# Rework of the per-turn register decoding for the merge walk, with new table encoding and a basis-major layout for the pair products

A Trainium2 kernel in raw Bass, reviewed for correctness before it was run.

## The reference

~~~python
import numpy as np
import jax
import jax.numpy as jnp
def _softmax(x, axis=-1):
    return jax.nn.softmax(x, axis=axis)
def _gelu(x):
    return jax.nn.gelu(x, approximate=True)
def _silu(x):
    return jax.nn.silu(x)
def _sigmoid(x):
    return jax.nn.sigmoid(x)
def _layernorm(x, axis=-1, eps=1e-05):
    m = jnp.mean(x, axis=axis, keepdims=True)
    v = jnp.var(x, axis=axis, keepdims=True)
    return (x - m) / jnp.sqrt(v + eps)
def _scatter_add(tgt, idx, src, axis=0):
    return tgt.at[idx].add(src)
def _segment_sum(src, seg, n):
    return jax.ops.segment_sum(src, seg, n)
kernel_name = 'mk_gnn_preln_d2_gnn_r32_6dccae'
def setup_inputs(seed: int=0):
    np.random.seed(seed)
    _w = jnp.asarray
    def _rec_inputs():
        import jax
        import jax.numpy as jnp
        _gk = jax.random.key(seed)
        x = -0.0003713 + 1 * jax.random.normal(jax.random.fold_in(_gk, 1), (3125, 128), jnp.float32)
        src = jax.random.randint(jax.random.fold_in(_gk, 2), (50000,), 0, 3125, jnp.int32)
        dst = jnp.minimum((3125 * jax.random.uniform(jax.random.fold_in(_gk, 3), (50000,)) ** 2.0).astype(jnp.int32), 99999)
        _o = jnp.argsort(dst, stable=True)
        src = src[_o]
        dst = dst[_o]
        edge_type_64 = jax.random.randint(jax.random.fold_in(_gk, 13), (50000,), 0, 64, jnp.int32)
        edge_weight1 = jax.random.uniform(jax.random.fold_in(_gk, 14), (50000, 1), jnp.float32, 0.0, 0.999998)
        return (x, src, dst, edge_type_64, edge_weight1)
    x, src, dst, edge_type_64, edge_weight1 = _rec_inputs()
    def _L0_gnn_setup():
        import jax, jax.numpy as jnp
        import numpy as np
        NUM_LAYERS = 3
        key = jax.random.key(seed)
        k1, k2, k3, k4, k5, k6 = jax.random.split(key, 6)
        N, E, IN, H, OUT = (3125, 50000, 128, 64, 128)
        x = jax.random.normal(k1, (N, IN), dtype=jnp.float32)
        edge_index = jax.random.randint(k2, (2, E), 0, N, dtype=jnp.int64)
        W_in = jax.random.normal(k3, (IN, H), dtype=jnp.float32) / np.sqrt(IN)
        b_in = jax.random.normal(k4, (H,), dtype=jnp.float32) * 0.01
        W_out = jax.random.normal(k5, (H, OUT), dtype=jnp.float32) / np.sqrt(H)
        b_out = jax.random.normal(k6, (OUT,), dtype=jnp.float32) * 0.01
        return {'x': x, 'edge_index': edge_index, 'W_in': W_in, 'b_in': b_in, 'W_out': W_out, 'b_out': b_out}
    _L0_gnn_all = _L0_gnn_setup()
    _L0_gnn_in = {k: v for k, v in _L0_gnn_all.items() if k in ('W_in', 'b_in', 'W_out', 'b_out')}
    del _L0_gnn_all
    def _L1_gnn_setup():
        import jax, jax.numpy as jnp
        import numpy as np
        N, E, IN, OUT, R, B = (625, 20000, 128, 128, 64, 16)
        key = jax.random.key(seed)
        ks = jax.random.split(key, 9)
        xav_w = float(np.sqrt(2.0 / (IN + OUT)))
        xav_c = float(np.sqrt(2.0 / (R + B)))
        return {'x': jax.random.normal(ks[0], (N, IN), jnp.float32), 'weight': jax.random.normal(ks[1], (B, IN, OUT), jnp.float32) * xav_w, 'w_comp': jax.random.normal(ks[2], (R, B), jnp.float32) * xav_c, 'h_bias': jnp.zeros((OUT,), jnp.float32), 'loop_weight': jax.random.normal(ks[3], (IN, OUT), jnp.float32) * xav_w, 'norm': jax.random.uniform(ks[4], (E, 1), jnp.float32), 'src': jax.random.randint(ks[5], (E,), 0, N, jnp.int32), 'dst': jax.random.randint(ks[6], (E,), 0, N, jnp.int32), 'etypes': jax.random.randint(ks[7], (E,), 0, R, jnp.int32)}
    _L1_gnn_all = _L1_gnn_setup()
    _L1_gnn_in = {k: v for k, v in _L1_gnn_all.items() if k in ('weight', 'w_comp', 'h_bias', 'loop_weight')}
    del _L1_gnn_all
    return {'x': x, 'src': src, 'dst': dst, 'edge_type_64': edge_type_64, 'edge_weight1': edge_weight1, 'L0_gnn_W_in': _L0_gnn_in['W_in'], 'L0_gnn_b_in': _L0_gnn_in['b_in'], 'L0_gnn_W_out': _L0_gnn_in['W_out'], 'L0_gnn_b_out': _L0_gnn_in['b_out'], 'L1_gnn_weight': _L1_gnn_in['weight'], 'L1_gnn_w_comp': _L1_gnn_in['w_comp'], 'L1_gnn_h_bias': _L1_gnn_in['h_bias'], 'L1_gnn_loop_weight': _L1_gnn_in['loop_weight']}
def reference(x, src, dst, edge_type_64, edge_weight1, L0_gnn_W_in, L0_gnn_b_in, L0_gnn_W_out, L0_gnn_b_out, L1_gnn_weight, L1_gnn_w_comp, L1_gnn_h_bias, L1_gnn_loop_weight):
    import jax
    import jax.numpy as jnp
    def _L0_gnn_ref(x, edge_index, W_in, b_in, W_out, b_out):
        import jax, jax.numpy as jnp
        import numpy as np
        NUM_LAYERS = 3
        N = x.shape[0]
        row, col = (edge_index[0], edge_index[1])
        h = x @ W_in + b_in
        deg = jax.ops.segment_sum(jnp.ones(row.shape[0], dtype=h.dtype), row, num_segments=N)
        deg_inv_sqrt = jnp.where(deg > 0, jax.lax.rsqrt(jnp.maximum(deg, 1.0)) * jnp.where(deg > 0, 1.0, 0.0), 0.0)
        edge_weight = deg_inv_sqrt[row] * deg_inv_sqrt[col]
        acc = h
        cur = h
        for _ in range(NUM_LAYERS):
            msgs = cur[col] * edge_weight[:, None]
            cur = jax.ops.segment_sum(msgs, row, num_segments=N)
            acc = acc + cur
        final = acc / (NUM_LAYERS + 1)
        return final @ W_out + b_out
    def _L1_gnn_ref(x, weight, w_comp, h_bias, loop_weight, norm, src, dst, etypes):
        import jax, jax.numpy as jnp
        import numpy as np
        N, E, IN, OUT, R, B = (625, 20000, 128, 128, 64, 16)
        W_rel = jnp.einsum('rb,bio->rio', w_comp, weight)
        h_all = jnp.einsum('ni,rio->nro', x, W_rel)
        msg = h_all[src, etypes] * norm
        agg = jax.ops.segment_sum(msg, dst, num_segments=x.shape[0])
        out = agg + h_bias + x @ loop_weight
        return jax.nn.relu(out)
    edge_index = jnp.stack([src, dst])
    h = jnp.maximum(_layernorm(x, axis=-1), 0.0)
    x = x + _L0_gnn_ref(h, edge_index, L0_gnn_W_in, L0_gnn_b_in, L0_gnn_W_out, L0_gnn_b_out)
    h = jnp.maximum(_layernorm(x, axis=-1), 0.0)
    x = x + _L1_gnn_ref(h, L1_gnn_weight, L1_gnn_w_comp, L1_gnn_h_bias, L1_gnn_loop_weight, edge_weight1, src, dst, edge_type_64)
    return x
_drawn_inputs = setup_inputs
def setup_inputs(seed=0):
    import zlib
    import numpy as np
    out = dict(_drawn_inputs(seed))
    spreads = {'L1_gnn_h_bias': (0.0, 0.1)}
    factors = {'L0_gnn_b_in': 4.105, 'L0_gnn_b_out': 4.963}
    for name, (base, spread) in spreads.items():
        noise = np.random.default_rng([zlib.crc32(name.encode()), seed]).standard_normal(out[name].shape)
        drawn = base * np.exp(spread * noise) if base else spread * noise
        out[name] = jnp.asarray(drawn.astype(out[name].dtype))
    for name, factor in factors.items():
        out[name] = (out[name] * factor).astype(out[name].dtype)
    return out
~~~

## The kernel before

This version passed the check below.

Parts that the change does not touch are left out, as marked.

~~~python
from contextlib import ExitStack
import numpy as np
import concourse.bass as bass
from concourse import mybir
F32 = mybir.dt.float32
BF16 = mybir.dt.bfloat16
I32 = mybir.dt.int32
I16 = mybir.dt.int16
U16 = mybir.dt.uint16
ALU = mybir.AluOpType
ACT = mybir.ActivationFunctionType
AX = mybir.AxisListType
ds = bass.ds
P = 128
N = 3125
E = 50000
FEAT = 128
HID = 64
BASES = 16
TYPES = 64
LAYERS = 3
EPS = 1e-5
NG = -(-N // P)
NPAD = NG * P
NT = -(-E // P)
TAIL = E - (NT - 1) * P
TC = -(-NT // P)
WIN = 16
WPG = P // WIN
NW = NG * WPG
HI = P // WIN
LO = NPAD // HI
S = NT + NW - 1
U = 10
TURNS = S // U
HALF = S // 2
RING = 4
FAR = 4095
FIELDS = 5
CCH = 8
COEF_MM, COEF_COPY = 6, 7
CHALF = CCH * P // 2
CBUF = 4
GCH = 16
CHUNKS = 4
GRING = CHUNKS * GCH
BATCH = 5
STARTS = (0, 5, 10, 15, 19, 23, NG)
NB = len(STARTS) - 1
SIZES = tuple(hi - lo for lo, hi in zip(STARTS, STARTS[1:]))
assert all(n % 2 == 0 or n == BATCH for n in SIZES)
PC0 = 11
CT_TURNS = -(-NT // CCH)
H_TURNS = -(-NG // 4)
PART = 3 * HID
BASE = 10
MASK = (1 << BASE) - 1
BLOCK = 256
assert max(S, NW, NT) <= MASK and NW % RING == 0
AT = 320
OUT_PARTS = tuple((max(g - 4, 3), g) for g in range(NG, 3, -4)) + ((0, 3),)
SLOT = 256
DIV, DIV_SHIFT = 5243, 21
assert N * DIV < 1 << 24 and all(n * DIV >> DIV_SHIFT == n // LO for n in range(N))
class Turn:
    def __init__(self, engine, name):
        self.engine = engine
        self.word, self.rest, self.twice, self.total, self.lap, self.turned, self.low = (
            engine.alloc_register(f"{name}_{what}")
            for what in ("word", "rest", "twice", "total", "lap", "turned", "low"))
        self.counts = [engine.alloc_register(f"{name}_count{i}") for i in range(2)]
    def start(self, top):
        self.engine.reg_alu(self.total, self.word, BASE, ALU.logical_shift_right)
        return self.value(top)
    def advance(self, top):
        self.engine.reg_alu(self.rest, self.word, 1, ALU.logical_shift_right)
        self.engine.reg_alu(self.twice, self.rest, 2, ALU.mult)
        self.engine.reg_alu(self.total, self.total, self.word, ALU.add)
        self.engine.reg_alu(self.total, self.total, self.twice, ALU.subtract)
        self.word, self.rest = self.rest, self.word
        return self.value(top)
    def value(self, top):
        self.counts.reverse()
        self.engine.reg_alu(self.counts[0], self.total, 1, ALU.max)
        return self.engine.snap(self.counts[0], min_val=1, max_val=top)
    def ring(self, n, before=0):
        at = self.counts[before]
        self.engine.reg_alu(self.lap, at, n.bit_length() - 1, ALU.logical_shift_right)
        self.engine.reg_alu(self.turned, self.lap, n, ALU.mult)
        self.engine.reg_alu(self.low, at, self.turned, ALU.subtract)
        return self.engine.snap(self.low, min_val=0, max_val=n - 1)
def tiles_view(flat, c0, c1):
    return flat[c0 * P * P:c1 * P * P].rearrange("(c t e) -> t c e", t=P, e=P)
def build(nc, x, src, dst, etype, norm, W_in, b_in, W_out, b_out, weight, w_comp, h_bias, loop_w, out):
    assert TURNS * U == S
    ctx = ExitStack()
    with ctx:
        def sb(name, shape, dt):
            return ctx.enter_context(nc.sbuf_tensor(name, shape, dt))
        def sem(name):
            return ctx.enter_context(nc.semaphore(name))
        coef_dram = nc.dram_tensor("coef_dram", (P, CT_TURNS * CCH * BASES), F32, kind="Internal").ap()
        x2_dram = nc.dram_tensor("x2_dram", (NPAD, FEAT), F32, kind="Internal").ap()
        h2_dram = nc.dram_tensor("h2_dram", (NPAD, FEAT), F32, kind="Internal").ap()
        CT = sb("CT", [P, NG, NPAD], BF16)
        u0 = sb("u0", [P, NG, PART], BF16)
        ohbuf = sb("ohbuf", [P, U * (P + LO)], BF16)
        acc = sb("acc", [P, NG, HID], F32)
        stage = sb("stage", [P, RING, LO], BF16)
        keys = sb("keys", [P, 2 * S], F32)
        keyP, loP = keys[:, 0:S], keys[:, S:2 * S]
        dlP = sb("dlP", [P, S], F32)
        src_col = sb("src_col", [P, NT], I32)
        iota16 = sb("iota16", [P, LO], I16)
        ident = sb("ident", [P, P], F32)
        ones_bf = sb("ones_bf", [P, P], BF16)
        zeros = sb("zeros", [P, LO], F32)
        dis = sb("dis", [P, NG], F32)
        small = sb("small", [P, 5, NG], F32)
        typ = sb("typ", [P, 1], F32)
        norm_col = sb("norm_col", [P, NT + 1], F32)
        wc_sb = sb("wc_sb", [P, 2, BASES], F32)
        coef_out = sb("coef_out", [P, 2, CCH * BASES], F32)
        idx_st = sb("idx_st", [P, CHUNKS, GCH], I32)
        tab_count = sb("tab_count", [1, TURNS], I32)
        tab_sum = sb("tab_sum", [1, TURNS, 2], I32)
        tab_pair = sb("tab_pair", [1, TURNS], I32)
        tab_end = sb("tab_end", [1, NW // 2], I32)
        tab_back = sb("tab_back", [1, NW // 2], I32)
        tab_tile = sb("tab_tile", [1, NT], U16)
        weights = sb("weights", [1, 2, U], F32)
        ohA = ohbuf[:, 0:U * P].rearrange("p (u k) -> p u k", u=U)
        ohB = ohbuf[:, U * P:].rearrange("p (u k) -> p u k", u=U)
# ... lines 134 to 136 left out
        ps = ctx.enter_context(nc.psum_tensor("ps", [P, 8, 512], F32))
# ... lines 138 to 194 left out
        at2 = [0]
        def carve2(n):
            at2[0] += n
            assert at2[0] <= after.shape[1]
# ... lines 199 to 201 left out
        coef = coef_flat.rearrange("p (t b) -> p t b", b=BASES)
        wrel = carve2(BASES * FEAT).rearrange("p (b o) -> p b o", b=BASES)
        loopw = carve2(FEAT)
        hb = carve2(1)
        x2 = carve2(NG * FEAT).rearrange("p (g f) -> p g f", g=NG)
        h2 = carve2(NG * FEAT).rearrange("p (g f) -> p g f", g=NG)
        relu_out = carve2(NPAD)
        h2T = carve2(NPAD)
        gpair = carve2(U * FEAT).rearrange("p (u f) -> p u f", u=U)
        kpair = carve2(U * WIN * BASES).rearrange("p (u d b) -> p u d b", u=U, b=BASES)
        zsb = carve2(2 * P * BASES).rearrange("p (h d b) -> p h d b", h=2, b=BASES)
        v_tmp = stage[:, :, :].rearrange("p r n -> p (r n)")[:, 0:4 * BATCH * HID].bitcast(F32)
        v_tmp = v_tmp.rearrange("p (k g h) -> p k g h", k=2, g=BATCH)
        ld_dst = sem("ld_dst")
        ld_src = sem("ld_src")
        ld_norm = sem("ld_norm")
        ld_x = sem("ld_x")
        ld_par = sem("ld_par")
        pool_c = sem("pool_c")
        dve_c = sem("dve_c")
# ... lines 222 to 259 left out
        x2_st = [sem(f"x2_st{b}") for b in range(2)]
        h2_st = [sem(f"h2_st{b}") for b in range(2)]
        ld_two = sem("ld_two")
        ld_coef = sem("ld_coef")
        ld_coefs = sem("ld_coefs")
        h2_in = sem("h2_in")
        x2_in = sem("x2_in")
        h2_turned = sem("h2_turned")
        h2_copied = sem("h2_copied")
        idx_ok = sem("idx_ok")
        g_in = [sem(f"g_in{i}") for i in range(GRING)]
        gathered = sem("gathered")
        pair_in = sem("pair_in")
        slots2 = sem("slots2")
        pairs2 = sem("pairs2")
        zcopied = sem("zcopied")
        zgrp = sem("zgrp")
        routed = sem("routed")
        turned_back = sem("turned_back")
        out_ready = sem("out_ready")
# ... lines 280 to 282 left out
        def _(sp):
            sp.wait_ge(pool_c, 5)
            full = TC - 1
            rest = NT - 1 - full * P
            def load_rows(row, flat, signal):
                sp.dma_start(row[:, 0:full, :], tiles_view(flat, 0, full)).then_inc(signal, 16)
                sp.dma_start(row[0:rest, full, :],
                             flat[full * P * P:(NT - 1) * P].rearrange("(t e) -> t e", e=P)).then_inc(signal, 16)
# ... lines 291 to 297 left out
            sp.dma_start(win_sb[:], W_in).then_inc(ld_par, 16)
            sp.dma_start(bin_sb[:], b_in.unsqueeze(0).broadcast_to([P, HID])).then_inc(ld_par, 16)
            for h in range(2):
                sp.dma_start(wc_sb[h * TYPES:(h + 1) * TYPES, h, :], w_comp).then_inc(ld_par, 16)
            sp.addr_align(BLOCK, offset=0, max_nops=0)
            with sp.Fori(0, NG) as g:
                for j in range(WPG):
                    sp.wait_ge(staged, g * WPG + (j + 1))
                    sp.dma_start(CT[WIN * j:WIN * (j + 1), ds(g, 1), :].rearrange("d a (h l) -> d (a h) l", h=HI),
                                 stage[:, j % RING, :]).then_inc(ct_in[j % RING], 16)
            sp.wait_ge(prop_done, (LAYERS - 1) * NG)
            sp.wait_ge(out_zero, 1)
            for h in range(2):
                sp.dma_start(wout2[h * HID:(h + 1) * HID, h, :], W_out).then_inc(ld_out, 16)
            sp.dma_start(bout, b_out.unsqueeze(0).broadcast_to([P, FEAT])).then_inc(ld_out, 16)
            def batch_rows(t, b):
                return t[STARTS[b] * P:STARTS[b + 1] * P].rearrange("(g p) f -> p g f", p=P)
# ... lines 315 to 323 left out
            for b in range(NB):
                if b == NB - 2:
                    sp.wait_ge(prop_done, LAYERS * NG)
                    sp.dma_start(wrel[:], weight.rearrange("b i o -> i b o")).then_inc(ld_two, 16)
                    sp.dma_start(loopw[:], loop_w).then_inc(ld_two, 16)
                    sp.dma_start(hb[:], h_bias.unsqueeze(1)).then_inc(ld_two, 16)
                    for half in range(2):
                        sp.wait_ge(coef_st[half], 16 * ((CT_TURNS + 1 - half) // 2))
                    sp.dma_start(coef[:, NT - U:NT, :].rearrange("p t b -> p (t b)"),
                                 coef_dram[:, (NT - U) * BASES:NT * BASES]).then_inc(ld_coef, 16)
                sp.wait_ge(x2_made, b + 1)
                sp.dma_start(batch_rows(x2_dram, b), x2b[:, b % 2, 0:SIZES[b]]).then_inc(x2_st[b % 2], 16)
# ... lines 336 to 340 left out
            sp.dma_start(coef[:, 0:NT - U, :].rearrange("p t b -> p (t b)"),
                         coef_dram[:, 0:(NT - U) * BASES]).then_inc(ld_coefs, 16)
            for b in range(2):
                sp.wait_ge(h2_st[b], 16 * ((NB + 1 - b) // 2))
# ... lines 345 to 349 left out
            with sp.Fori(0, NT // GRING) as k:
                for i in range(GRING):
                    sp.wait_ge(g_in[i], (k + 1) * 16)
                    sp.sem_inc(gathered, 1)
            for i in range(NT % GRING):
                sp.wait_ge(g_in[i], 16 * (NT // GRING + 1))
                sp.sem_inc(gathered, 1)
            for i, (lo, hi) in enumerate(OUT_PARTS):
# ... lines 358 to 364 left out
        def _(pool):
            pool.memset(dst_i[:, TC - 1, :], FAR).then_inc(pool_c, 1)
            pool.memset(src_i[:, TC - 1, :], 0).then_inc(pool_c, 1)
            pool.memset(norm_f[:, TC - 1, :], 0.0).then_inc(pool_c, 1)
            pool.memset(x_sb[:, NG - 1, :], 0.0).then_inc(pool_c, 1)
            pool.memset(wc_sb[:], 0.0).then_inc(pool_c, 1)
            pool.iota(iota_i[:], pattern=[[1, S]], base=0, channel_multiplier=0).then_inc(pool_c, 1)
            pool.iota(tidx_i[:], pattern=[[P, TC]], base=0, channel_multiplier=1).then_inc(pool_c, 1)
            pool.memset(ident[:], 0.0).then_inc(pool_c, 1)
            pool.wait_ge(pool_c, 8)
            pool.affine_select(out=ident[:], in_=ident[:], compare_op=ALU.not_equal, fill=1.0, base=0,
                               pattern=[[-1, P]], channel_multiplier=1).then_inc(pool_c, 1)
            pool.memset(ones_bf[:], 1.0).then_inc(pool_c, 1)
            pool.memset(zeros[:], 0.0).then_inc(pool_c, 1)
            for u in range(U):
                pool.memset(weights[:, 0, u:u + 1], float(1 << u - 1) if u else 0.0).then_inc(pool_c, 1)
                pool.memset(weights[:, 1, u:u + 1], float(1 << U - 1 - u) if u else 0.0).then_inc(pool_c, 1)
            pool.wait_ge(dve_c, 2)
            def load_types(turn, b):
                lo = turn * (CCH * P)
                span = slice(lo, lo + CCH * P) if isinstance(turn, int) else ds(lo, CCH * P)
                pool.dma_start(cbuf[:, b, :].bitcast(I32),
                               etype[span].rearrange("(h e) -> h e", h=2).unsqueeze(1)
                               .broadcast_to([2, TYPES, CHALF])).then_inc(et_in[b], 16)
            def type_rows(b, loaded):
                pool.wait_ge(et_in[b], loaded)
                pool.sem_inc(passed, 1)
                pool.tensor_scalar(cbuf[:, b, :], cbuf[:, b, :].bitcast(I32), typ[:, 0:1], None,
                                   ALU.is_equal).then_inc(typed, 1)
            def store_coefs(turn, half):
                pool.wait_ge(coef_cp, turn + 1)
                at = turn * (CCH * BASES)
                span = slice(at, at + CCH * BASES) if isinstance(turn, int) else ds(at, CCH * BASES)
                pool.dma_start(coef_dram[:, span], coef_out[:, half]).then_inc(coef_st[half], 16)
            for b in range(CBUF):
                load_types(b, b)
# ... lines 401 to 414 left out
            pool.dma_start(cbuf[0:TYPES, 0, :].bitcast(I32), etype[first_edge:first_edge + CHALF].unsqueeze(0)
                           .broadcast_to([TYPES, CHALF])).then_inc(et_in[0], 16)
            rest = E - first_edge - CHALF
            pool.dma_start(cbuf[TYPES:P, 0, 0:rest].bitcast(I32), etype[first_edge + CHALF:E].unsqueeze(0)
                           .broadcast_to([TYPES, rest])).then_inc(et_in[0], 16)
            type_rows(3, loads)
            store_coefs(last - 3, 1)
# ... lines 422 to 427 left out
            for b in range(NB):
                pool.wait_ge(x_in[b % 2], 16 * (b // 2 + 1) + (16 if b == NB - 1 else 0))
                rows = x2b[:, b % 2, 0:SIZES[b]]
                pool.tensor_tensor(rows, rows, bout.unsqueeze(1).broadcast_to([P, SIZES[b], FEAT]),
# ... lines 432 to 434 left out
            def gather(k, part, n, wait):
                if wait:
                    pool.load(reg_t, tab_tile[0:1, ds(k * -GCH + (NT + GRING - GCH), 1)])
                    pool.wait_ge(pair_in, pool.snap(reg_t))
                    pool.sem_inc(passed, 1)
                src_at = ds(k * -GCH + (NT - GCH), n) if not isinstance(k, int) else slice(NT - k * GCH - n, NT - k * GCH)
# ... lines 441 to 458 left out
        def _(dve):
# ... lines 460 to 477 left out
            for c in range(TC):
                step(dve.tensor_scalar(stepM[:, c, :], iota_s[:], af[:, c:c + 1], None, ALU.is_ge), False)
                step(dve.tensor_scalar(endM[:, c, :], iota_s[:, 0:NW], wf[:, c:c + 1], None, ALU.is_ge), False)
            dve.wait_ge(dve_c, count[0])
            dve.sem_inc(tables_in, 1)
            step(dve.tensor_single_scalar(dl_i[:], dst_i[:], WIN - 1, ALU.bitwise_and), False)
# ... lines 484 to 499 left out
            step(dve.tensor_tensor(end_f[:, 1:], ps[:, 2, 0:NW], iota_s[:, 0:NW], ALU.add), False)
            dve.wait_ge(dve_c, count[0])
            for c in range(TC):
                step(dve.tensor_scalar(onT[:, c, :], ts_s[:], tidx[:, c:c + 1], None, ALU.is_equal), False)
            dve.wait_ge(dve_c, count[0])
            dve.sem_inc(tables_in, 1)
            step(dve.tensor_tensor(ws_s[:], iota_s[:], ts_s[:], ALU.subtract), False)
# ... lines 507 to 523 left out
            step(dve.tensor_scalar(tab_tile[:, whole:NT], ps[0:1, TC - 1, AT:AT + NT - whole], -2.0, 2.0 * S,
                                   ALU.mult, ALU.add), False)
            dve.wait_ge(dve_c, count[0])
            dve.sem_inc(tables_in, 1)
            turn = lambda row: row[0:1, :].rearrange("p (c u) -> p c u", u=U)
            turn_at = lambda row, u: turn(row)[:, :, u]
            pair_of = lambda lo: end_f[0:1, 1:].rearrange("p (w k) -> p w k", k=2)[:, :, lo]
            dve.wait_ge(pool_c, PC0 + 2 * U)
            step(dve.memset(moves[0:1, 0:1], 0.0), False)
            step(dve.tensor_tensor(moves[0:1, 1:S], ws_s[0:1, 1:S], ws_s[0:1, 0:S - 1], ALU.subtract))
            for k in range(2):
                step(dve.tensor_tensor(turn(moved[:, k]), turn(moves), weights[:, k].unsqueeze(1).broadcast_to([1, TURNS, U]),
                                       ALU.mult), k == 1)
            step(dve.tensor_reduce(bits[0:1], moved[0:1].rearrange("p k (c u) -> p k c u", u=U), AX.X, ALU.add))
            unit = float(1 << BASE)
            step(dve.scalar_tensor_tensor(tab_count[:], turn_at(ws_s, 0), unit, bits[0:1, 0], ALU.mult, ALU.add), False)
            step(dve.scalar_tensor_tensor(tab_sum[:, :, 0], turn_at(ws_s, U - 1), -unit, bits[0:1, 1], ALU.mult, ALU.add), False)
            step(dve.scalar_tensor_tensor(tab_pair[:], turn_at(ts_s, U - 1), unit, bits[0:1, 1], ALU.mult, ALU.add))
            step(dve.tensor_single_scalar(tab_count[:], tab_count[:], unit, ALU.add), False)
            step(dve.tensor_single_scalar(tab_sum[:, :, 0], tab_sum[:, :, 0], NW * unit, ALU.add), False)
            step(dve.tensor_scalar(tab_pair[:], tab_pair[:], -1.0, NT * unit + ((1 << U - 1) - 1), ALU.mult, ALU.add), False)
            step(dve.scalar_tensor_tensor(tab_end[:], pair_of(1), float(1 << BASE), pair_of(0), ALU.mult, ALU.add))
            step(dve.tensor_single_scalar(tab_end[:], tab_end[:], float(MASK + 2), ALU.add), False)
            before = lambda hi: end_f[0:1, 0:NW].rearrange("p (w k) -> p w k", k=2)[:, :, hi]
            step(dve.scalar_tensor_tensor(tab_back[:], before(1), float(1 << BASE), before(0), ALU.mult, ALU.add))
            step(dve.tensor_scalar(tab_back[:], tab_back[:], -1.0, float((S - 1) * (MASK + 2)), ALU.mult, ALU.add), False)
            step(dve.tensor_scalar(turn_f[0:1, :], iota_s[0:1, 0:TURNS + 1], float(U), -1.0, ALU.mult, ALU.add))
            starts = end_f[0:1, 0:NW].rearrange("p (g w) -> p g w", w=WPG)[:, :, 0]
            step(dve.tensor_tensor(grpM[0:1], starts.unsqueeze(2).broadcast_to([1, NG, TURNS + 1]),
                                   turn_f[0:1, :].unsqueeze(1).broadcast_to([1, NG, TURNS + 1]), ALU.is_ge))
            step(dve.tensor_reduce(grp_f[0:1, :], grpM[0:1].rearrange("p g c -> p c g"), AX.X, ALU.add))
            step(dve.scalar_tensor_tensor(tab_sum[:, :, 1], grp_f[0:1, 0:TURNS], 32.0, grp_f[0:1, 1:TURNS + 1],
                                          ALU.mult, ALU.add), False)
            dve.wait_ge(dve_c, count[0])
            dve.sem_inc(tables_in, 1)
            def finish_h():
                dve.wait_ge(ld_par, 64)
                dve.wait_ge(hmul, H_TURNS)
                for bank in range(4, 8):
                    lo = 8 * (bank - 4)
                    n = min(8, NG - lo)
                    step(dve.tensor_tensor(acc[:, lo:lo + n, :], ps[:, bank, 0:n * HID].rearrange("p (g h) -> p g h", h=HID),
                                           bin_sb[:, :].unsqueeze(1).broadcast_to([P, n, HID]), ALU.add), False)
                dve.wait_ge(dve_c, count[0])
                dve.sem_inc(setup_over, 1)
            def finish_coefs(c, half, stored):
                dve.wait_ge(coef_mm, c + 1)
                if stored is not None:
                    dve.wait_ge(coef_st[half], stored)
                tiles = slice(c * CCH, (c + 1) * CCH) if isinstance(c, int) else ds(c * CCH, CCH)
                dve.tensor_tensor(coef_out[:, half].rearrange("p (t b) -> p t b", b=BASES),
                                  ps[:, 4, 0:CCH * BASES].rearrange("p (t b) -> p t b", b=BASES),
                                  norm_col[:, tiles].unsqueeze(2).broadcast_to([P, CCH, BASES]),
                                  ALU.mult).then_inc(coef_cp, 1)
            def onehots(c, half=None, stored=None):
                first = isinstance(c, int) and c == 0
                for u in range(U):
                    if not first and u % 5 == 0:
                        dve.wait_ge(pairs_done, c * U + (u + 5 - U))
                    s = c * U + u
                    col = slice(s, s + 1) if isinstance(s, int) else ds(s, 1)
                    if u % 5 == 0:
                        cols = slice(s, s + 5) if isinstance(s, int) else ds(s, 5)
                        dve.tensor_tensor(ohA[:, u:u + 5, :], iota16[:, 0:P].unsqueeze(1).broadcast_to([P, 5, P]),
                                          keyP[:, cols].unsqueeze(2).broadcast_to([P, 5, P]),
                                          ALU.is_equal).then_inc(oh_ready, 1)
                    dve.tensor_scalar(ohB[:, u, :], iota16[:], loP[:, col], None, ALU.is_equal).then_inc(oh_ready, 1)
                    if half is not None and u == COEF_COPY:
                        finish_coefs(c - 1, half, stored)
# ... lines 593 to 627 left out
            def between_blocks(b):
# ... lines 629 to 634 left out
                if even < SIZES[b]:
                    step(dve.tensor_tensor(rows[:, even, :], ps[:, 6, 3 * P:4 * P], rows[:, even, :], ALU.add), False)
                dve.wait_ge(dve_c, count[0])
                dve.sem_inc(x2_added, 1)
                gs = slice(STARTS[b], STARTS[b + 1])
# ... lines 640 to 644 left out
            for layer in range(LAYERS):
                for b in range(NB):
# ... lines 647 to 660 left out
                        step(dve.tensor_tensor(v, v, dis_b, ALU.mult))
                        thirds(u1 if layer % 2 == 0 else u0, b)
                    else:
                        dve.wait_ge(dve_c, count[0])
                        dve.sem_inc(acc_done, 1)
                        if b:
                            between_blocks(b - 1)
            between_blocks(NB - 1)
            dve.wait_ge(ld_coef, 16)
            pairs = Turn(dve, "pair")
            iota_w = iota16[:, 0:WIN].unsqueeze(2).broadcast_to([P, WIN, BASES])
            def operands(c, first=False):
                row = slice(TURNS - 1 - c, TURNS - c) if isinstance(c, int) else ds(c * -1 + (TURNS - 1), 1)
                dve.load(pairs.word, tab_pair[0:1, row])
                tiles = [pairs.start(NT)]
                for u in range(U):
                    if u % 2 == 0:
                        if u:
                            tiles.append(pairs.advance(NT))
                        tiles.append(pairs.advance(NT))
                        dve.wait_ge(gathered, tiles[u + 1])
                        if not first:
                            dve.wait_ge(pairs2, c * U + (u + 2 - U))
                    s = c * -U + (S - 1 - u)
                    slot = pairs.ring(GRING, before=1 - u % 2)
                    dve.tensor_copy(gpair[:, u:u + 1, :], gring[:, ds(slot, 1), :]).then_inc(pair_in, 1)
                    col = slice(s, s + 1) if isinstance(s, int) else ds(s, 1)
                    dve.scalar_tensor_tensor(kpair[:, u, :, :], iota_w, dlP[:, col],
                                             coef_flat[:, ds(tiles[u] * -BASES + NT * BASES, BASES)].unsqueeze(1)
                                             .broadcast_to([P, WIN, BASES]),
                                             ALU.is_equal, ALU.mult).then_inc(pair_in, 1)
            operands(0, first=True)
            dve.wait_ge(ld_coefs, 16)
            dve.addr_align(BLOCK, offset=0, max_nops=0)
            with dve.Fori(1, TURNS - 1) as c:
                operands(c)
            def add_x2(i):
                lo, hi = OUT_PARTS[i]
                dve.wait_ge(turned_back, i + 1)
# ... lines 700 to 708 left out
        def _(pe):
            pe.wait_ge(pool_c, PC0)
            pe.wait_ge(tables_in, 1)
            for h in range(2):
# ... lines 713 to 752 left out
                    at = (q % 2 * 4 + i) * HID
                    last = pe.matmul(ps[:, 4 + q // 2, at:at + HID], hT[:, q % 2, i * P:(i + 1) * P],
                                     win_sb[:], start=True, stop=True)
                last.then_inc(hmul, 1)
            pe.wait_ge(tables_in, 4)
            pe.wait_ge(setup_over, 1)
            zb, zw = zeros[:, 0:P // 2].bitcast(BF16), zeros[:, 0:256].bitcast(BF16)
            for r in range(RING):
                pe.matmul(ps[:, r, :], zb, zw, start=True, stop=True).then_inc(slots_free, 1)
            counted = Turn(pe, "count")
            def count_pairs(c, b=None, first=False):
                pe.load(counted.word, tab_count[0:1, slice(c, c + 1) if isinstance(c, int) else ds(c, 1)])
                counted.start(NW)
                for u in range(U):
                    if u % 2 == 0:
                        if u:
                            counted.advance(NW)
                        window1 = counted.advance(NW)
                        pe.wait_ge(oh_ready, c * (U + 2) + ((u + 2) + ((u + 1) // 5 + 1)))
                        pe.wait_ge(slots_free, window1)
                    slot = counted.ring(RING, before=1 - u % 2)
                    pe.matmul(ps[:, ds(slot, 1), 0:LO], ohA[:, u, :], ohB[:, u, :], start=False, stop=True,
                              skip_group_check=True).then_inc(pairs_done, 1)
                    if b is not None and u == COEF_MM:
                        if not first:
                            pe.wait_ge(coef_cp, c)
                        pe.wait_ge(typed, c + 1)
                        for i in range(CCH // 2):
                            both = ps[:, 4, 0:CCH * BASES].rearrange("p (h t b) -> p h t b", h=2, b=BASES)
                            last = pe.matmul(both[:, :, i, :], cbuf[:, b, i * P:(i + 1) * P], wc_sb[:],
                                             start=True, stop=True)
                        last.then_inc(coef_mm, 1)
# ... lines 785 to 789 left out
            def add_degrees(k):
                for r in range(RING):
                    pe.wait_ge(ct_in[r], 16 * (k + 1) * (WPG // RING))
                for m in range(NG):
                    last = pe.matmul(ps[:, 7, m:m + 1], CT[:, k, m * P:(m + 1) * P], ones_bf[:, 0:1],
# ... lines 795 to 856 left out
            for r in range(RING):
                pe.matmul(ps[:, r, :], zb, zw, start=True, stop=True).then_inc(slots2, 1)
            pe.wait_ge(h2_in, 16)
            for b in range(NG // BATCH):
# ... lines 861 to 865 left out
                last.then_inc(h2_turned, 1)
            pe.wait_ge(h2_copied, NG // BATCH)
            pe.wait_ge(ld_two, 48)
            def group_output(g):
                half = g % 2
                pe.wait_ge(zcopied, g * WPG + WPG)
                pe.wait_ge(routed, g + 1)
                bank = ps[:, ds(half + RING, 1), 0:P].rearrange("p a n -> p (a n)")
                for b in range(BASES):
                    rows = zsb[:, ds(half, 1), :, b].rearrange("p a d -> p (a d)")
                    pe.matmul(bank, wrel[:, b, :], rows, start=(b == 0), stop=False)
                pe.matmul(bank, loopw[:], h2T[:, ds(g * -P + (NG - 1) * P, P)], start=False, stop=True).then_inc(zgrp, 1)
            summed = Turn(pe, "sum")
            groups_reg = pe.alloc_register("groups")
            done_reg, now_reg = (pe.alloc_register(n) for n in ("groups_done", "groups_now"))
            def sum_pairs(c):
                n = TURNS - 1 - c if isinstance(c, int) else c * -1 + (TURNS - 1)
                pe.load([summed.word, groups_reg], tab_sum[0:1, slice(n, n + 1) if isinstance(c, int) else ds(n, 1), :]
                        .rearrange("p c k -> p (c k)"))
                summed.start(NW)
                for u in range(U):
                    if u % 2 == 0:
                        if u:
                            summed.advance(NW)
                        windows = summed.advance(NW)
                        pe.wait_ge(pair_in, (c * U + u) * 2 + 4)
                        pe.wait_ge(slots2, windows)
                    slot = summed.ring(RING, before=1 - u % 2)
                    pe.matmul(ps[:, ds(slot, 1), 0:WIN * BASES], gpair[:, u, :],
                              kpair[:, u, :, :].rearrange("p d b -> p (d b)"), start=False, stop=True,
                              skip_group_check=True).then_inc(pairs2, 1)
            def complete_groups():
                pe.reg_alu(done_reg, groups_reg, 31, ALU.bitwise_and)
                pe.reg_alu(now_reg, groups_reg, 5, ALU.logical_shift_right)
                done = pe.snap(done_reg, min_val=0, max_val=NG)
                now = pe.snap(now_reg, min_val=0, max_val=NG)
                with pe.If(done < now):
                    with pe.Fori(done, now) as g:
                        group_output(g)
# ... lines 905 to 928 left out
        def _(act):
# ... lines 930 to 932 left out
            def copy_turned(q):
                n = min(4, NG - 4 * q)
                act.wait_ge(htrans, q + 1)
                if q >= 2:
                    act.wait_ge(hmul, q - 1)
                act.copy(hT[:, q % 2, 0:n * P], ps[:, q % 2, 0:n * P]).then_inc(hcopied, 1)
            for g in range(NG):
                act.activation(x_sb[:, g, :], x_sb[:, g, :], ACT.Relu, bias=small[:, 1, g:g + 1],
# ... lines 941 to 947 left out
            def window_end(j):
                word = act.snap(wreg[j // 2], min_val=1, max_val=S * (MASK + 2))
                return (word >> BASE) & MASK if j % 2 else word & MASK
            def copy_windows(g, first=False):
                act.load(wreg, tab_end[0:1, slice(0, WPG // 2) if first else ds(g * (WPG // 2), WPG // 2)])
                for j in range(WPG):
                    act.wait_ge(pairs_done, window_end(j))
                    if not (first and j < RING):
                        act.wait_ge(ct_in[j % RING], g * 32 + (16 if j >= RING else 0))
                    bank = (j + 1) % RING
                    act.copy(stage[:, j % RING, :], ps[:, bank, 0:LO]).then_inc(staged, 1)
                    act.wait_ge(staged, g * WPG + (j + 1))
                    act.copy(ps[:, bank, 0:LO], zeros[:]).then_inc(slots_free, 1)
            copy_windows(0, first=True)
            act.addr_align(BLOCK, offset=0, max_nops=0)
# ... lines 963 to 966 left out
            def copy_acc(b):
# ... lines 968 to 972 left out
                if SIZES[b] % 2:
                    act.mul(fT[0:HID, n:n + P], ps[0:HID, 6, n:n + P], 1.0 / (LAYERS + 1)).then_inc(acc_c, 1)
                act.wait_ge(acc_c, sum(1 + n % 2 for n in SIZES[0:b + 1]))
                act.sem_inc(acc_copied, 1)
            def make_h2(b):
# ... lines 978 to 992 left out
            for b in range(NG // BATCH):
                act.wait_ge(h2_turned, b + 1)
                at = 2048 + (b % 2) * 1024
                act.copy(h2T[:, b * BATCH * P:(b + 1) * BATCH * P], psf[:, at:at + BATCH * P]).then_inc(h2_copied, 1)
            act.sem_inc(routed, 2)
            def copy_sums(k, half):
                n = WPG // 2
                first = (NG - 1 - k) * n if isinstance(k, int) else k * -n + (NG - 1) * n
                act.load(wreg, tab_back[0:1, slice(first, first + n) if isinstance(k, int) else ds(first, n)])
                for i in range(WPG):
                    j = WPG - 1 - i
                    bank = -j % RING
                    act.wait_ge(pairs2, window_end(j))
                    act.copy(zsb[:, half, j * WIN:(j + 1) * WIN, :].rearrange("p d b -> p (d b)"),
                             ps[:, bank, 0:WIN * BASES]).then_inc(zcopied, 1)
                    act.wait_ge(zcopied, k * WPG + (i + 1))
                    act.copy(ps[:, bank, 0:WIN * BASES], zeros[:, 0:WIN * BASES]).then_inc(slots2, 1)
            def route(k, half):
                act.wait_ge(zgrp, k + 1)
                at = slice((NG - 1 - k) * P, (NG - k) * P) if isinstance(k, int) else ds(k * -P + (NG - 1) * P, P)
                act.activation(relu_out[:, at], ps[:, RING + half, 0:P], ACT.Relu, bias=hb[:, 0:1]).then_inc(routed, 1)
            copy_sums(0, 0)
            copy_sums(1, 1)
            act.addr_align(BLOCK, offset=0, max_nops=0)
# ... lines 1017 to 1023 left out
            route(NG - 1, 0)
def norm_stats(dve, step, rows, stats, mv, n):
    for g in range(n):
        step(dve.bn_stats(stats[:, g, :], rows[:, g, :]), g == n - 1)
# ... lines 1028 to 1033 left out
_ORDER = ("x", "src", "dst", "edge_type_64", "edge_weight1", "L0_gnn_W_in", "L0_gnn_b_in", "L0_gnn_W_out",
          "L0_gnn_b_out", "L1_gnn_weight", "L1_gnn_w_comp", "L1_gnn_h_bias", "L1_gnn_loop_weight")
def kernel(**inputs):
# ... lines 1037 to 1040 left out
    for name in _ORDER:
# ... lines 1042 to 1045 left out
        args.append(nc.dram_tensor(name, a.shape, mybir.dt.from_np(a.dtype), kind="ExternalInput").ap())
    out = nc.dram_tensor("out", (N, FEAT), F32, kind="ExternalOutput").ap()
# ... lines 1048 to 1050 left out
~~~

## The change

The change shortens the register work that the PE and DVE sequencers do for each (tile, window) pair. The table words now hold the starting count in their low ten bits and the step flags above it. `Turn` decodes them into fresh, never rewritten registers that `snap` takes over with `donate=True`, and ring positions become a single mask. `kpair` and `zsb` are laid out basis-major, so each basis row that `group_output` streams is contiguous, and the `dlP` offset is computed once per turn and shared by its pairs.

~~~diff
--- before.py
+++ after.py
@@ -62,34 +62,35 @@
 SLOT = 256
 DIV, DIV_SHIFT = 5243, 21
 assert N * DIV < 1 << 24 and all(n * DIV >> DIV_SHIFT == n // LO for n in range(N))
 class Turn:
-    def __init__(self, engine, name):
-        self.engine = engine
-        self.word, self.rest, self.twice, self.total, self.lap, self.turned, self.low = (
-            engine.alloc_register(f"{name}_{what}")
-            for what in ("word", "rest", "twice", "total", "lap", "turned", "low"))
-        self.counts = [engine.alloc_register(f"{name}_count{i}") for i in range(2)]
-    def start(self, top):
-        self.engine.reg_alu(self.total, self.word, BASE, ALU.logical_shift_right)
-        return self.value(top)
-    def advance(self, top):
-        self.engine.reg_alu(self.rest, self.word, 1, ALU.logical_shift_right)
-        self.engine.reg_alu(self.twice, self.rest, 2, ALU.mult)
-        self.engine.reg_alu(self.total, self.total, self.word, ALU.add)
-        self.engine.reg_alu(self.total, self.total, self.twice, ALU.subtract)
-        self.word, self.rest = self.rest, self.word
-        return self.value(top)
-    def value(self, top):
-        self.counts.reverse()
-        self.engine.reg_alu(self.counts[0], self.total, 1, ALU.max)
-        return self.engine.snap(self.counts[0], min_val=1, max_val=top)
-    def ring(self, n, before=0):
-        at = self.counts[before]
-        self.engine.reg_alu(self.lap, at, n.bit_length() - 1, ALU.logical_shift_right)
-        self.engine.reg_alu(self.turned, self.lap, n, ALU.mult)
-        self.engine.reg_alu(self.low, at, self.turned, ALU.subtract)
-        return self.engine.snap(self.low, min_val=0, max_val=n - 1)
+    def __init__(self, engine, name, top):
+        self.engine, self.name, self.top = engine, name, top
+        self.made = 0
+    def register(self):
+        self.made += 1
+        return self.engine.alloc_register(f"{self.name}{self.made}")
+    def alu(self, a, b, op):
+        out = self.register()
+        self.engine.reg_alu(out, a, b, op)
+        return out
+    def new_word(self):
+        self.word, self.left = self.register(), U - 1
+        return self.word
+    def first(self):
+        self.total = self.alu(self.word, MASK, ALU.bitwise_and)
+        return self.count()
+    def next(self):
+        self.left -= 1
+        grown = self.alu(self.word, 1 << BASE + self.left, ALU.is_ge)
+        taken = self.alu(grown, 1 << BASE + self.left, ALU.mult)
+        self.word = self.alu(self.word, taken, ALU.subtract)
+        self.total = self.alu(self.total, grown, ALU.add)
+        return self.count()
+    def count(self):
+        return self.total, self.engine.snap(self.total, donate=True, min_val=1, max_val=self.top)
+    def place(self, total, ring):
+        return self.engine.snap(self.alu(total, ring - 1, ALU.bitwise_and), donate=True, min_val=0, max_val=ring - 1)
 def tiles_view(flat, c0, c1):
     return flat[c0 * P * P:c1 * P * P].rearrange("(c t e) -> t c e", t=P, e=P)
 def build(nc, x, src, dst, etype, norm, W_in, b_in, W_out, b_out, weight, w_comp, h_bias, loop_w, out):
     assert TURNS * U == S
@@ -110,8 +111,9 @@
         keys = sb("keys", [P, 2 * S], F32)
         keyP, loP = keys[:, 0:S], keys[:, S:2 * S]
         dlP = sb("dlP", [P, S], F32)
         src_col = sb("src_col", [P, NT], I32)
+        idx_st = sb("idx_st", [P, CHUNKS, GCH], I32)
         iota16 = sb("iota16", [P, LO], I16)
         ident = sb("ident", [P, P], F32)
         ones_bf = sb("ones_bf", [P, P], BF16)
         zeros = sb("zeros", [P, LO], F32)
@@ -120,9 +122,8 @@
         typ = sb("typ", [P, 1], F32)
         norm_col = sb("norm_col", [P, NT + 1], F32)
         wc_sb = sb("wc_sb", [P, 2, BASES], F32)
         coef_out = sb("coef_out", [P, 2, CCH * BASES], F32)
-        idx_st = sb("idx_st", [P, CHUNKS, GCH], I32)
         tab_count = sb("tab_count", [1, TURNS], I32)
         tab_sum = sb("tab_sum", [1, TURNS, 2], I32)
         tab_pair = sb("tab_pair", [1, TURNS], I32)
         tab_end = sb("tab_end", [1, NW // 2], I32)
@@ -207,10 +208,10 @@
         h2 = carve2(NG * FEAT).rearrange("p (g f) -> p g f", g=NG)
         relu_out = carve2(NPAD)
         h2T = carve2(NPAD)
         gpair = carve2(U * FEAT).rearrange("p (u f) -> p u f", u=U)
-        kpair = carve2(U * WIN * BASES).rearrange("p (u d b) -> p u d b", u=U, b=BASES)
-        zsb = carve2(2 * P * BASES).rearrange("p (h d b) -> p h d b", h=2, b=BASES)
+        kpair = carve2(U * WIN * BASES).rearrange("p (u b d) -> p u b d", u=U, b=BASES)
+        zsb = carve2(2 * P * BASES).rearrange("p (h b d) -> p h b d", h=2, b=BASES)
         v_tmp = stage[:, :, :].rearrange("p r n -> p (r n)")[:, 0:4 * BATCH * HID].bitcast(F32)
         v_tmp = v_tmp.rearrange("p (k g h) -> p k g h", k=2, g=BATCH)
         ld_dst = sem("ld_dst")
         ld_src = sem("ld_src")
@@ -265,10 +266,10 @@
         h2_in = sem("h2_in")
         x2_in = sem("x2_in")
         h2_turned = sem("h2_turned")
         h2_copied = sem("h2_copied")
+        g_in = [sem(f"g_in{i}") for i in range(GRING)]
         idx_ok = sem("idx_ok")
-        g_in = [sem(f"g_in{i}") for i in range(GRING)]
         gathered = sem("gathered")
         pair_in = sem("pair_in")
         slots2 = sem("slots2")
         pairs2 = sem("pairs2")
@@ -376,10 +377,10 @@
                                pattern=[[-1, P]], channel_multiplier=1).then_inc(pool_c, 1)
             pool.memset(ones_bf[:], 1.0).then_inc(pool_c, 1)
             pool.memset(zeros[:], 0.0).then_inc(pool_c, 1)
             for u in range(U):
-                pool.memset(weights[:, 0, u:u + 1], float(1 << u - 1) if u else 0.0).then_inc(pool_c, 1)
-                pool.memset(weights[:, 1, u:u + 1], float(1 << U - 1 - u) if u else 0.0).then_inc(pool_c, 1)
+                pool.memset(weights[:, 0, u:u + 1], float(1 << BASE + U - 1 - u) if u else 0.0).then_inc(pool_c, 1)
+                pool.memset(weights[:, 1, u:u + 1], float(1 << BASE + u - 1) if u else 0.0).then_inc(pool_c, 1)
             pool.wait_ge(dve_c, 2)
             def load_types(turn, b):
                 lo = turn * (CCH * P)
                 span = slice(lo, lo + CCH * P) if isinstance(turn, int) else ds(lo, CCH * P)
@@ -534,15 +535,13 @@
             for k in range(2):
                 step(dve.tensor_tensor(turn(moved[:, k]), turn(moves), weights[:, k].unsqueeze(1).broadcast_to([1, TURNS, U]),
                                        ALU.mult), k == 1)
             step(dve.tensor_reduce(bits[0:1], moved[0:1].rearrange("p k (c u) -> p k c u", u=U), AX.X, ALU.add))
-            unit = float(1 << BASE)
-            step(dve.scalar_tensor_tensor(tab_count[:], turn_at(ws_s, 0), unit, bits[0:1, 0], ALU.mult, ALU.add), False)
-            step(dve.scalar_tensor_tensor(tab_sum[:, :, 0], turn_at(ws_s, U - 1), -unit, bits[0:1, 1], ALU.mult, ALU.add), False)
-            step(dve.scalar_tensor_tensor(tab_pair[:], turn_at(ts_s, U - 1), unit, bits[0:1, 1], ALU.mult, ALU.add))
-            step(dve.tensor_single_scalar(tab_count[:], tab_count[:], unit, ALU.add), False)
-            step(dve.tensor_single_scalar(tab_sum[:, :, 0], tab_sum[:, :, 0], NW * unit, ALU.add), False)
-            step(dve.tensor_scalar(tab_pair[:], tab_pair[:], -1.0, NT * unit + ((1 << U - 1) - 1), ALU.mult, ALU.add), False)
+            step(dve.scalar_tensor_tensor(tab_count[:], turn_at(ws_s, 0), 1.0, bits[0:1, 0], ALU.add, ALU.add), False)
+            step(dve.scalar_tensor_tensor(tab_sum[:, :, 0], turn_at(ws_s, U - 1), -1.0, bits[0:1, 1], ALU.mult, ALU.add), False)
+            step(dve.scalar_tensor_tensor(tab_pair[:], turn_at(ts_s, U - 1), 1.0, bits[0:1, 1], ALU.mult, ALU.add))
+            step(dve.tensor_single_scalar(tab_sum[:, :, 0], tab_sum[:, :, 0], float(NW), ALU.add), False)
+            step(dve.tensor_scalar(tab_pair[:], tab_pair[:], -1.0, float(NT + ((1 << U - 1) - 1 << BASE)), ALU.mult, ALU.add), False)
             step(dve.scalar_tensor_tensor(tab_end[:], pair_of(1), float(1 << BASE), pair_of(0), ALU.mult, ALU.add))
             step(dve.tensor_single_scalar(tab_end[:], tab_end[:], float(MASK + 2), ALU.add), False)
             before = lambda hi: end_f[0:1, 0:NW].rearrange("p (w k) -> p w k", k=2)[:, :, hi]
             step(dve.scalar_tensor_tensor(tab_back[:], before(1), float(1 << BASE), before(0), ALU.mult, ALU.add))
@@ -666,29 +665,30 @@
                         if b:
                             between_blocks(b - 1)
             between_blocks(NB - 1)
             dve.wait_ge(ld_coef, 16)
-            pairs = Turn(dve, "pair")
-            iota_w = iota16[:, 0:WIN].unsqueeze(2).broadcast_to([P, WIN, BASES])
+            pairs = Turn(dve, "pair", NT)
+            iota_w = iota16[:, 0:WIN].unsqueeze(1).broadcast_to([P, BASES, WIN])
             def operands(c, first=False):
                 row = slice(TURNS - 1 - c, TURNS - c) if isinstance(c, int) else ds(c * -1 + (TURNS - 1), 1)
-                dve.load(pairs.word, tab_pair[0:1, row])
-                tiles = [pairs.start(NT)]
+                dve.load(pairs.new_word(), tab_pair[0:1, row])
+                counts = [pairs.first()]
                 for u in range(U):
                     if u % 2 == 0:
                         if u:
-                            tiles.append(pairs.advance(NT))
-                        tiles.append(pairs.advance(NT))
-                        dve.wait_ge(gathered, tiles[u + 1])
+                            counts.append(pairs.next())
+                        counts.append(pairs.next())
+                        dve.wait_ge(gathered, counts[u + 1][1])
                         if not first:
                             dve.wait_ge(pairs2, c * U + (u + 2 - U))
-                    s = c * -U + (S - 1 - u)
-                    slot = pairs.ring(GRING, before=1 - u % 2)
-                    dve.tensor_copy(gpair[:, u:u + 1, :], gring[:, ds(slot, 1), :]).then_inc(pair_in, 1)
-                    col = slice(s, s + 1) if isinstance(s, int) else ds(s, 1)
-                    dve.scalar_tensor_tensor(kpair[:, u, :, :], iota_w, dlP[:, col],
-                                             coef_flat[:, ds(tiles[u] * -BASES + NT * BASES, BASES)].unsqueeze(1)
-                                             .broadcast_to([P, WIN, BASES]),
+                    total, tiles = counts[u]
+                    back = U - 1 - u
+                    dve.tensor_copy(gpair[:, u:u + 1, :], gring[:, ds(pairs.place(total, GRING), 1), :]).then_inc(pair_in, 1)
+                    dl = dlP[:, back:S - U + back + 1]
+                    dl = dl[:, S - U - c * U:S - U - c * U + 1] if isinstance(c, int) else dl[:, ds(c * -U + (S - U), 1)]
+                    dve.scalar_tensor_tensor(kpair[:, u, :, :], iota_w, dl,
+                                             coef_flat[:, ds(tiles * -BASES + NT * BASES, BASES)].unsqueeze(2)
+                                             .broadcast_to([P, BASES, WIN]),
                                              ALU.is_equal, ALU.mult).then_inc(pair_in, 1)
             operands(0, first=True)
             dve.wait_ge(ld_coefs, 16)
             dve.addr_align(BLOCK, offset=0, max_nops=0)
@@ -758,22 +758,21 @@
             pe.wait_ge(setup_over, 1)
             zb, zw = zeros[:, 0:P // 2].bitcast(BF16), zeros[:, 0:256].bitcast(BF16)
             for r in range(RING):
                 pe.matmul(ps[:, r, :], zb, zw, start=True, stop=True).then_inc(slots_free, 1)
-            counted = Turn(pe, "count")
+            counted = Turn(pe, "count", NW)
             def count_pairs(c, b=None, first=False):
-                pe.load(counted.word, tab_count[0:1, slice(c, c + 1) if isinstance(c, int) else ds(c, 1)])
-                counted.start(NW)
+                pe.load(counted.new_word(), tab_count[0:1, slice(c, c + 1) if isinstance(c, int) else ds(c, 1)])
+                counts = [counted.first()]
                 for u in range(U):
                     if u % 2 == 0:
                         if u:
-                            counted.advance(NW)
-                        window1 = counted.advance(NW)
+                            counts.append(counted.next())
+                        counts.append(counted.next())
                         pe.wait_ge(oh_ready, c * (U + 2) + ((u + 2) + ((u + 1) // 5 + 1)))
-                        pe.wait_ge(slots_free, window1)
-                    slot = counted.ring(RING, before=1 - u % 2)
-                    pe.matmul(ps[:, ds(slot, 1), 0:LO], ohA[:, u, :], ohB[:, u, :], start=False, stop=True,
-                              skip_group_check=True).then_inc(pairs_done, 1)
+                        pe.wait_ge(slots_free, counts[u + 1][1])
+                    pe.matmul(ps[:, ds(counted.place(counts[u][0], RING), 1), 0:LO], ohA[:, u, :], ohB[:, u, :], start=False,
+                              stop=True, skip_group_check=True).then_inc(pairs_done, 1)
                     if b is not None and u == COEF_MM:
                         if not first:
                             pe.wait_ge(coef_cp, c)
                         pe.wait_ge(typed, c + 1)
@@ -871,29 +870,28 @@
                 pe.wait_ge(zcopied, g * WPG + WPG)
                 pe.wait_ge(routed, g + 1)
                 bank = ps[:, ds(half + RING, 1), 0:P].rearrange("p a n -> p (a n)")
                 for b in range(BASES):
-                    rows = zsb[:, ds(half, 1), :, b].rearrange("p a d -> p (a d)")
+                    rows = zsb[:, ds(half, 1), b, :].rearrange("p a d -> p (a d)")
                     pe.matmul(bank, wrel[:, b, :], rows, start=(b == 0), stop=False)
                 pe.matmul(bank, loopw[:], h2T[:, ds(g * -P + (NG - 1) * P, P)], start=False, stop=True).then_inc(zgrp, 1)
-            summed = Turn(pe, "sum")
+            summed = Turn(pe, "sum", NW)
             groups_reg = pe.alloc_register("groups")
             done_reg, now_reg = (pe.alloc_register(n) for n in ("groups_done", "groups_now"))
             def sum_pairs(c):
                 n = TURNS - 1 - c if isinstance(c, int) else c * -1 + (TURNS - 1)
-                pe.load([summed.word, groups_reg], tab_sum[0:1, slice(n, n + 1) if isinstance(c, int) else ds(n, 1), :]
+                pe.load([summed.new_word(), groups_reg], tab_sum[0:1, slice(n, n + 1) if isinstance(c, int) else ds(n, 1), :]
                         .rearrange("p c k -> p (c k)"))
-                summed.start(NW)
+                counts = [summed.first()]
                 for u in range(U):
                     if u % 2 == 0:
                         if u:
-                            summed.advance(NW)
-                        windows = summed.advance(NW)
+                            counts.append(summed.next())
+                        counts.append(summed.next())
                         pe.wait_ge(pair_in, (c * U + u) * 2 + 4)
-                        pe.wait_ge(slots2, windows)
-                    slot = summed.ring(RING, before=1 - u % 2)
-                    pe.matmul(ps[:, ds(slot, 1), 0:WIN * BASES], gpair[:, u, :],
-                              kpair[:, u, :, :].rearrange("p d b -> p (d b)"), start=False, stop=True,
+                        pe.wait_ge(slots2, counts[u + 1][1])
+                    pe.matmul(ps[:, ds(summed.place(counts[u][0], RING), 1), 0:WIN * BASES], gpair[:, u, :],
+                              kpair[:, u, :, :].rearrange("p b d -> p (b d)"), start=False, stop=True,
                               skip_group_check=True).then_inc(pairs2, 1)
             def complete_groups():
                 pe.reg_alu(done_reg, groups_reg, 31, ALU.bitwise_and)
                 pe.reg_alu(now_reg, groups_reg, 5, ALU.logical_shift_right)
@@ -1002,10 +1000,10 @@
                 for i in range(WPG):
                     j = WPG - 1 - i
                     bank = -j % RING
                     act.wait_ge(pairs2, window_end(j))
-                    act.copy(zsb[:, half, j * WIN:(j + 1) * WIN, :].rearrange("p d b -> p (d b)"),
-                             ps[:, bank, 0:WIN * BASES]).then_inc(zcopied, 1)
+                    act.copy(zsb[:, half, :, j * WIN:(j + 1) * WIN],
+                             ps[:, bank, 0:WIN * BASES].rearrange("p (b d) -> p b d", b=BASES)).then_inc(zcopied, 1)
                     act.wait_ge(zcopied, k * WPG + (i + 1))
                     act.copy(ps[:, bank, 0:WIN * BASES], zeros[:, 0:WIN * BASES]).then_inc(slots2, 1)
             def route(k, half):
                 act.wait_ge(zgrp, k + 1)
~~~

## The check

The check is the build for the chip, then a run in the instruction-level simulator with its race detector on. The run must end, and the outputs must be finite and agree with the reference within bounds. The ways it can end:

A. it passes
B. a data race: two accesses to the same memory (SBUF, PSUM or DRAM) that nothing orders, a PSUM bank conflict among them
C. a semaphore race: a wait that different increments can meet, or an increment or clear that is not ordered with a wait and can change what the wait sees
D. deadlock or hang: instructions wait on each other for ever, whether the build finds the cycle, the simulator stops, or the run times out
E. NaN or inf turns up in an output or on the way
F. wrong values: finite, but they differ from the reference by more than the check allows
G. a read of memory that was never written or still holds another tile's data, or an access out of bounds
H. the build refuses the kernel: no space, an operand or instruction that the hardware rules do not allow, or a check of the builder such as low-precision accumulation
I. the chip stops the program with an error

## The review, before the run

**Table encoding.** The constants are NT=391, NW=200, S=590, U=10, TURNS=59, BASE=10.
- `weights[:, 0, u]` is `1 << BASE+U-1-u`, which is 2^18 at u=1 and 2^10 at u=9. `weights[:, 1, u]` is the mirror image.
- The largest word is about 511·1024+391 = 523655, below 2^24, so the fp32 arithmetic and int32 stores are exact.
- `tab_count` = ws+1+bits, with low part 1..200.
- `tab_sum` is negative for a moment (bits−ws, into I32), then gets `float(NW)`, giving low part 1..200.
- `tab_pair` = (NT−ts) + (511<<10 − bits), with low part 1..391. Its flags are the complement, because a step that does not move the window moves the tile.
- No low part reaches 1024 or goes below 1, so nothing borrows from the flags. Dropping the old `max(total, 1)` is therefore harmless.

**Decoding.** `left` starts at 9. The first `next()` tests 2^18 and the ninth tests 2^10.
- The forward table puts u=1 at 2^18. The backward tables put u=9 there, and that is the first step walking back. Both orders match.
- After the top flag is subtracted, the word is below the next power of two, so `is_ge` gives exactly that flag.
- Nine `next()` calls per turn match U−1, and `counts[u + 1]` exists at every even u.

**Rings.** GRING=64 and RING=4 are powers of two, so the mask equals the old remainder.
- Counting uses bank (ws+1)&3, against ACT's `(j + 1) % RING`.
- Summing uses (200−ws)&3, against ACT's `-j % RING`.
- The gather slot is still (NT−ts) mod 64.
- Old `before=1 - u % 2` picked the count of pair u, and `counts[u]` is the same one.

**Semaphores.** `slots_free`, `slots2` and `gathered` are still awaited for the later pair of each two through `counts[u + 1][1]`. `pair_in` still rises by 2 per pair, against `(c * U + u) * 2 + 4`. `pairs2`, `pairs_done`, `zcopied` and `zgrp` keep their increments. The removed `tab_count` step is absorbed because later DVE waits use `count[0]`. Pool still makes 2·U weight memsets for `PC0 + 2 * U`. An explicit wait follows the first `tab_pair` write, before the second pass over `tab_sum` and `tab_pair`.

**Layout.** `kpair` is (u b d): `iota_w` varies along d and `coef_flat` is broadcast along d. The matmul flattens to b·16+d. ACT reads PSUM as `p (b d) -> p b d` and writes `zsb[:, half, :, j*WIN:(j+1)*WIN]`. PE reads `zsb[:, ds(half, 1), b, :]`, 128 contiguous values, against `wrel[:, b, :]`. All four sites agree. Each half of `zsb` still covers the same bytes, so reuse remains covered by `zcopied` on the way in and the unchanged route and `zgrp` handshake on the way out.

**Bounds.** The `dl` window is 581 wide. The loop offset `c * -U + 580` runs from 570 down to 10, and adding `back` gives S−1−u−cU as before. The coefficient offset runs from 0 to 6240.

**Moved declarations.** `idx_st` and `g_in` change allocation order only. Sizes and users stay the same, and every start remains a multiple of the element size.

**Least trust: `Turn` registers.** Each turn now asks for about 48 registers (1 word, 1 first total, 36 for the steps, 10 places). Several turns are unrolled on PE. That is fine if lifetimes are allocated, and live ranges here are short. The old code's undonated snaps, about 20 per unrolled turn, suggest reuse already worked. Donated totals are read again by `next()` and `place()` but never rewritten, so the values cannot go stale. `is_ge` as a register operation, returning 0 or 1, is new here; a builder refusal would come from that or from register pressure.

**Numerics.** Each output sums the same products in the same order.

Chances: A 80%, B 2%, C 1%, D 3%, E 1%, F 4%, G 1%, H 7%, I 1%.

Forecast: A

## The result

The version passed the check. It also gave the right result on a Trainium2 chip.

## Which parts matter

Each of these was run through the same check:

- the change without its part at lines 380 to 544 (from `pool.memset(weights[:, 0, u:u + 1], float(1 << u - 1) if u else 0.0).t`) of the kernel before: deadlocked ("DeadlockException: Deadlock detected! / simulate(): machine quiescent with 7 timeline(s) still parked — deadlock: /   core 0 I-3407: parked on SemWait { wait: SyncWait { sync_type: semaphore, id: 115, ant_name: Some("slots_free"), wait_mode: sem_ge_reg, wait_value: None, wait_reg: Some("PE_count102") }, receive_overhead_ns: 12 }")

## Why

**The word format and its decoder agree.** The rebuilt words keep the starting count in the low ten bits and the nine step flags above. `first` reads `self.word, MASK`. The nine calls of `next` test 2^18 down to 2^10 through `1 << BASE + self.left`.

Counting walks forward, so u=1 needs 2^18, and `float(1 << BASE + U - 1 - u)` gives it. The sums and operands walk back from u=9, and `float(1 << BASE + u - 1)` gives 2^18 there. The low parts are 1 to 200 for windows and 1 to 391 for tiles, so they never reach 1024 and never borrow from a flag. The largest word is about 523655. The Trainium skill's page "VectorE: DVE Perf Modes" says its fp32 arithmetic keeps integers exact only below 2^24, and this word is far below.

**The run with a part left out decides how much this matters.** It kept the old weights and tables under the new decoder. The old `tab_count` word is (ws+1)·1024 plus flags weighted `1 << u - 1`, so `first` reads the flags as the count.

PE parked on `slots_free` with register `PE_count102`. A traced `count_pairs` call makes 48 registers: one word, one first total, 4 for each of nine `next` calls and ten places. Register 102 is therefore the sixth of the third traced call, the total after its first `next()`, which is the wait at u=0. The lines that say which trip that call serves are left out.

In code order, PE's `pe.wait_ge(slots_free, counts[u + 1][1])` stands before the matmul that raises `pairs_done`. ACT's `act.wait_ge(pairs_done, window_end(j))` stands before the copy of zeros that raises `slots_free`. PE thus waits for a release that ACT can give only after PE issues more matmuls.

The data make this plausible. `dst` is the square of a uniform number, so the first 16-node window holds about 28 tiles. A first window move near pair 28 would sit at u=8 of turn 2 and be read as a count near 128, while only the four seeding increments exist. The earlier turns would read 0 or 1 and pass. The message prints no register value, so these numbers are worked out, not observed.

**Registers keep their values.** Each `alu` call writes a new register, and `count` donates the total to `snap`. The later `next` and `place` only read it.

**Ring positions.** The mask `ring - 1` equals the old remainder because the rings are 4 and 64. ACT's `(j + 1) % RING` and `-j % RING` match the counts modulo 4. A ring that is not a power of two would have sent pairs to the wrong slot; not run.

**Layout.** The writer of `kpair` broadcasts `coef_flat` along d. The matmul flattens `"p b d -> p (b d)"`. ACT splits PSUM as `"p (b d) -> p b d"`, and PE reads `zsb[:, ds(half, 1), b, :]`. A `kpair` writer left in d-major order would have given finite wrong sums, because both dimensions are 16; not run. A `zsb` site left so would not fit the 16 by 128 shape.

**Ordering.** `slots2` and `pairs2` still guard the sum banks. `pair_in` still rises by two per pair against `(c * U + u) * 2 + 4`. `zcopied` still comes before the reads of `zsb`.

The evidence does not settle which of the other parts is needed alone: the layout, the `dlP` view and the moved declarations were not run separately. No timing is shown.

## On a chip

The version also gave the right result on a chip, though no number of runs is shown. A simulator pass alone leaves open addresses held in registers: by the Trainium skill's page "SBUF — State Buffer", neither the ISA assert nor the compiler back end checks their alignment. By the code, the new register offsets step by whole rows or elements of their tensors.

## The review in hindsight

The forecast was right. The deciding step was the match of table to decoder, with flag order against walking direction as one part of it: "The forward table puts u=1 at 2^18. The backward tables put u=9 there, and that is the first step walking back." The run with the old tables under the new decoder deadlocked, so the match of table and decoder is what the change stands on. That run moved the fields as well as the flag order, so it does not test the flag order alone.

The count of "about 48 registers" per turn also held. It is what lets `PE_count102` be placed at the u=0 wait of the third traced call.

One flaw is real. The place of least trust was the number of registers and the new `is_ge` register operation, and H got the largest chance after A. The review did not say what a mismatch between table and decoder would do. `max_val=self.top` passed to `snap`, here NW, does not keep a wait value attainable, and `slots_free` starts at four. A word that decodes too high can therefore show first as a wait that cannot be met, before any wrong value reaches the output. The two waits that face each other, `slots_free` on PE and `pairs_done` on ACT, would have shown that from the code.

## What to carry to other kernels

When a packed word changes format, check every builder and every decoder as one piece: field positions, flag order against walking direction, and the largest value against the engine's exact integer range. Where a decoded number becomes a semaphore wait, compare it with the increments that can exist before that wait. An old table under a new decoder can deadlock, as the run with that part left out did.
